# Projection phase: key normalisation moved from VectorE's rope step to an in-place ScalarE scaling one unit later, with new semaphore ordering

A Trainium2 kernel in raw Bass, reviewed for correctness before it was run.

## The reference

~~~python
import numpy as np
import jax
import jax.numpy as jnp
def _softmax(x, axis=-1):
    return jax.nn.softmax(x, axis=axis)
def _gelu(x):
    return jax.nn.gelu(x, approximate=True)
def _silu(x):
    return jax.nn.silu(x)
def _sigmoid(x):
    return jax.nn.sigmoid(x)
def _layernorm(x, axis=-1, eps=1e-05):
    m = jnp.mean(x, axis=axis, keepdims=True)
    v = jnp.var(x, axis=axis, keepdims=True)
    return (x - m) / jnp.sqrt(v + eps)
def _scatter_add(tgt, idx, src, axis=0):
    return tgt.at[idx].add(src)
def _segment_sum(src, seg, n):
    return jax.ops.segment_sum(src, seg, n)
kernel_name = 'mk_cond_resid_d2_seqx_r8_217b00'
def setup_inputs(seed: int=0):
    np.random.seed(seed)
    _w = jnp.asarray
    def _rec_inputs():
        import jax
        import jax.numpy as jnp
        _rk = jax.random.key(seed)
        x = -0.0005207 + 1.001 * jax.random.normal(jax.random.fold_in(_rk, 1), (32, 32, 512), jnp.float32)
        _lenS = 32 - jax.random.randint(jax.random.fold_in(_rk, 7), (32,), 0, max(1, 32 // 4) + 1, jnp.int32)
        _lenS2 = 32 - jax.random.randint(jax.random.fold_in(_rk, 8), (32,), 0, max(1, 32 // 4) + 1, jnp.int32)
        itok_Bx16_0_63 = jax.random.randint(jax.random.fold_in(_rk, 11), (32, 16), 0, 64, jnp.int32)
        itok_B_207_1644 = jax.random.randint(jax.random.fold_in(_rk, 12), (32,), 207, 1645, jnp.int32)
        itok_B_0_15 = jax.random.randint(jax.random.fold_in(_rk, 13), (32,), 0, 16, jnp.int32)
        return (x, itok_Bx16_0_63, itok_B_207_1644, itok_B_0_15)
    x, itok_Bx16_0_63, itok_B_207_1644, itok_B_0_15 = _rec_inputs()
    def _L0_cond_setup():
        import jax, jax.numpy as jnp
        import numpy as np
        B, S, HID = (4, 128, 512)
        D, HQ, HK = (128, 32, 8)
        PAGES, PSIZE, NPP = (64, 32, 16)
        THETA = 10000.0
        EPS = 1e-06
        SCALE = 1.0 / float(np.sqrt(D))
        def _rmsnorm(t, w):
            var = jnp.mean(t * t, axis=-1, keepdims=True)
            return t * jax.lax.rsqrt(var + EPS) * w
        def _rope(t, pos):
            inv_freq = 1.0 / THETA ** (jnp.arange(0, D, 2, dtype=jnp.float32) / D)
            freqs = pos[..., None].astype(jnp.float32) * inv_freq
            cos = jnp.cos(freqs)[:, :, None, :]
            sin = jnp.sin(freqs)[:, :, None, :]
            t1, t2 = (t[..., :D // 2], t[..., D // 2:])
            return jnp.concatenate([t1 * cos - t2 * sin, t2 * cos + t1 * sin], axis=-1)
        key = jax.random.key(seed)
        ks = jax.random.split(key, 10)
        x = jax.random.normal(ks[0], (B, S, HID), jnp.float32)
        Wq = jax.random.normal(ks[1], (HQ * D, HID), jnp.float32) * 0.02
        Wk = jax.random.normal(ks[2], (HK * D, HID), jnp.float32) * 0.02
        Wv = jax.random.normal(ks[3], (HK * D, HID), jnp.float32) * 0.02
        Wo = jax.random.normal(ks[4], (HID, HQ * D), jnp.float32) * 0.02
        q_norm_w = jax.random.uniform(ks[5], (D,), jnp.float32)
        k_norm_w = jax.random.uniform(ks[6], (D,), jnp.float32)
        k_cache = jax.random.normal(ks[7], (PAGES, PSIZE, HK, D), jnp.float32)
        v_cache = jax.random.normal(ks[8], (PAGES, PSIZE, HK, D), jnp.float32)
        block_table = jnp.arange(B * NPP, dtype=jnp.int32).reshape(B, NPP)
        cache_seqlens = jax.random.randint(ks[9], (B,), 0, 475).astype(jnp.int32)
        return dict(x=x, Wq=Wq, Wk=Wk, Wv=Wv, Wo=Wo, q_norm_w=q_norm_w, k_norm_w=k_norm_w, k_cache=k_cache, v_cache=v_cache, block_table=block_table, cache_seqlens=cache_seqlens)
    _L0_cond_all = _L0_cond_setup()
    _L0_cond_in = {k: v for k, v in _L0_cond_all.items() if k in ('Wq', 'Wk', 'Wv', 'Wo', 'q_norm_w', 'k_norm_w', 'k_cache', 'v_cache')}
    del _L0_cond_all
    def _L1_cond_setup():
        import jax, jax.numpy as jnp
        import numpy as np
        B, C, T = (64, 32, 512)
        S, D = (16, 32)
        key = jax.random.key(seed)
        k1, k2, k3 = jax.random.split(key, 3)
        x = jax.random.normal(k1, (B, C, T), dtype=jnp.float32)
        condition = jax.random.randint(k2, (B,), 0, S, dtype=jnp.int64)
        bound = float(np.sqrt(6.0 / C))
        weights = jax.random.uniform(k3, (S, C, D), dtype=jnp.float32, minval=-bound, maxval=bound)
        return {'x': x, 'condition': condition, 'weights': weights}
    _L1_cond_all = _L1_cond_setup()
    _L1_cond_in = {k: v for k, v in _L1_cond_all.items() if k in ('weights',)}
    del _L1_cond_all
    return {'x': x, 'itok_Bx16_0_63': itok_Bx16_0_63, 'itok_B_207_1644': itok_B_207_1644, 'itok_B_0_15': itok_B_0_15, 'L0_cond_Wq': _L0_cond_in['Wq'], 'L0_cond_Wk': _L0_cond_in['Wk'], 'L0_cond_Wv': _L0_cond_in['Wv'], 'L0_cond_Wo': _L0_cond_in['Wo'], 'L0_cond_q_norm_w': _L0_cond_in['q_norm_w'], 'L0_cond_k_norm_w': _L0_cond_in['k_norm_w'], 'L0_cond_k_cache': _L0_cond_in['k_cache'], 'L0_cond_v_cache': _L0_cond_in['v_cache'], 'L1_cond_weights': _L1_cond_in['weights']}
def reference(x, itok_Bx16_0_63, itok_B_207_1644, itok_B_0_15, L0_cond_Wq, L0_cond_Wk, L0_cond_Wv, L0_cond_Wo, L0_cond_q_norm_w, L0_cond_k_norm_w, L0_cond_k_cache, L0_cond_v_cache, L1_cond_weights):
    import jax
    import jax.numpy as jnp
    def _L0_cond_ref(x, Wq, Wk, Wv, Wo, q_norm_w, k_norm_w, k_cache, v_cache, block_table, cache_seqlens):
        import jax, jax.numpy as jnp
        import numpy as np
        B, S, HID = (4, 128, 512)
        D, HQ, HK = (128, 32, 8)
        PAGES, PSIZE, NPP = (64, 32, 16)
        THETA = 10000.0
        EPS = 1e-06
        SCALE = 1.0 / float(np.sqrt(D))
        def _rmsnorm(t, w):
            var = jnp.mean(t * t, axis=-1, keepdims=True)
            return t * jax.lax.rsqrt(var + EPS) * w
        def _rope(t, pos):
            inv_freq = 1.0 / THETA ** (jnp.arange(0, D, 2, dtype=jnp.float32) / D)
            freqs = pos[..., None].astype(jnp.float32) * inv_freq
            cos = jnp.cos(freqs)[:, :, None, :]
            sin = jnp.sin(freqs)[:, :, None, :]
            t1, t2 = (t[..., :D // 2], t[..., D // 2:])
            return jnp.concatenate([t1 * cos - t2 * sin, t2 * cos + t1 * sin], axis=-1)
        bsz, seqlen, _ = x.shape
        q = jnp.einsum('bsd,ed->bse', x, Wq).reshape(bsz, seqlen, HQ, D)
        k = jnp.einsum('bsd,ed->bse', x, Wk).reshape(bsz, seqlen, HK, D)
        v = jnp.einsum('bsd,ed->bse', x, Wv).reshape(bsz, seqlen, HK, D)
        q = _rmsnorm(q, q_norm_w)
        k = _rmsnorm(k, k_norm_w)
        pos = cache_seqlens[:, None] + jnp.arange(seqlen)[None, :]
        q = _rope(q, pos)
        k = _rope(k, pos)
        L = NPP * PSIZE
        kc = k_cache[block_table].reshape(bsz, L, HK, D)
        vc = v_cache[block_table].reshape(bsz, L, HK, D)
        k_all = jnp.concatenate([kc, k], axis=1)
        v_all = jnp.concatenate([vc, v], axis=1)
        valid_c = jnp.arange(L)[None, :] < cache_seqlens[:, None]
        valid = jnp.concatenate([valid_c, jnp.ones((bsz, seqlen), dtype=bool)], axis=1)
        rep = HQ // HK
        k_all = jnp.repeat(k_all, rep, axis=2)
        v_all = jnp.repeat(v_all, rep, axis=2)
        scores = jnp.einsum('bqhd,bkhd->bhqk', q, k_all) * SCALE
        scores = jnp.where(valid[:, None, None, :], scores, -1e+30)
        probs = jax.nn.softmax(scores, axis=-1)
        o = jnp.einsum('bhqk,bkhd->bqhd', probs, v_all)
        o = o.reshape(bsz, seqlen, HQ * D)
        return jnp.einsum('bse,de->bsd', o, Wo)
    def _L1_cond_ref(x, condition, weights):
        import jax, jax.numpy as jnp
        import numpy as np
        B, C, T = (64, 32, 512)
        S, D = (16, 32)
        W = weights[condition]
        return jnp.einsum('bct,bcd->bdt', x, W)
    x = x + _L0_cond_ref(x, L0_cond_Wq, L0_cond_Wk, L0_cond_Wv, L0_cond_Wo, L0_cond_q_norm_w, L0_cond_k_norm_w, L0_cond_k_cache, L0_cond_v_cache, itok_Bx16_0_63, itok_B_207_1644)
    x = x + _L1_cond_ref(x, itok_B_0_15, L1_cond_weights)
    return x
_drawn_inputs = setup_inputs
def setup_inputs(seed=0):
    import zlib
    import numpy as np
    out = dict(_drawn_inputs(seed))
    spreads = {}
    factors = {'L0_cond_Wk': 8.0,
     'L0_cond_Wv': 8.0,
     'L0_cond_k_norm_w': 8.0,
     'L0_cond_k_cache': 4.297,
     'L0_cond_v_cache': 3.16}
    for name, (base, spread) in spreads.items():
        noise = np.random.default_rng([zlib.crc32(name.encode()), seed]).standard_normal(out[name].shape)
        drawn = base * np.exp(spread * noise) if base else spread * noise
        out[name] = jnp.asarray(drawn.astype(out[name].dtype))
    for name, factor in factors.items():
        out[name] = (out[name] * factor).astype(out[name].dtype)
    return out
~~~

## The kernel before

This version passed the check below.

Parts that the change does not touch are left out, as marked.

~~~python
from contextlib import ExitStack
import numpy as np
import concourse.bass as bass
from concourse import mybir
F32 = mybir.dt.float32
F32R = mybir.dt.float32r
I32 = mybir.dt.int32
ALU = mybir.AluOpType
ACT = mybir.ActivationFunctionType
AX = mybir.AxisListType
P = 128
B, S, HID = 32, 32, 512
D, HQ, HK = 128, 32, 8
R = HQ // HK
PAGES, PSIZE, NPP = 64, 32, 16
CACHED = NPP * PSIZE
KEYS = CACHED + S
HALF = KEYS // 2
NPG = NPP + 1
PLACES = NPP + 2
TOK = B * S
TILES = TOK // P
BT = P // S
KC = HID // P
NC_ = 512
CHUNKS = 2 * HK * D // NC_ + HQ * D // NC_
EPS = 1e-6
SCALE = 1.0 / float(np.sqrt(D))
MASKED = -1e30
UNITS = B * HK
KEPT = 2
HI_AT = (1, 3, 4, 5)
LO_AT = (2, 4, 5, 6)
GATHER_LAG = 6
GATHER_AT = (1, 3, 5, 6)
ATTN_IN = 16 * (3 + BT)
VCH = CACHED // P
TRIP = 16
MAGIC = 1.5 * 2.0 ** 23
# ... lines 40 to 42 left out
class Unit:
    def __init__(self, base, j):
        self.base, self.j = base, j
    def back(self, n):
        return Unit(self.base, self.j - n)
    def n(self, plus=0):
        return self.base + (self.j + plus)
    def static(self):
        return isinstance(self.base, int)
    def within(self, end):
        return not self.static() or 0 <= self.n() < end
    def slot(self, k):
        return self.j % k
# ... lines 56 to 62 left out
class Scope:
    def __init__(self, nc):
        self.nc, self.ctx = nc, ExitStack()
    def sb(self, name, shape, dt=F32):
        return self.ctx.enter_context(self.nc.sbuf_tensor(name, shape, dt))
    def ps(self, name, shape, dt=F32):
        return self.ctx.enter_context(self.nc.psum_tensor(name, shape, dt))
    def sem(self, name):
        return self.ctx.enter_context(self.nc.semaphore(name))
# ... lines 72 to 109 left out
def page_numbers(nc, table, b):
    return nc.values_load_multi_w_load_instructions(table[0:1, bass.ds(b * NPP, NPP)], engines=(mybir.EngineType.SP,),
                                                    min_val=0, max_val=PAGES - 1,
                                                    skip_runtime_bounds_check_because="a page number is below PAGES, and the DMA that uses it is checked")[1]
def gather_values(nc, sh, v_c, par, chunks):
    for c in chunks:
# ... lines 116 to 123 left out
def load_fresh_v(nc, sh, v_f, par, b):
    src = v_f[bass.ds(b, 1)].rearrange("o s (k e d) -> s e (o k) d", e=2, d=D)
    for odd in range(2):
        nc.sync.dma_start(sh.v_fresh[odd * S:(odd + 1) * S, par, :, :], src[:, odd, :, :]).then_inc(sh.vf_in[par], 16)
def heads4(ap):
    return ap.rearrange("p (h d) -> p h d", d=D)
def project(nc, sh, xT, w_all, seq_tile, seq, inv_freq, sidx, q_w, k_w, pages, page_of_chunk, kT, v_c, iota, ident_d, kq_f, v_f):
    s = Scope(nc)
    sb, sem = s.sb, s.sem
    with s.ctx:
# ... lines 134 to 139 left out
        TD, TH = TILES * D, TILES * D // 2
# ... lines 141 to 151 left out
        ang = part(k1, 0, TH, [TILES], "td")
        turn = part(k1, TH, TH, [TILES], "td")
        sin_t = part(k1, 2 * TH, TH, [TILES], "td")
        cos_t = part(k1, 3 * TH, TH, [TILES], "td")
        rope_c = part(v1, 0, 2 * TD, [2, TILES], "qtd")
        rope_s = part(v1, 2 * TD, 2 * TD, [2, TILES], "qtd")
        sq = part(spare, 0, 2 * NC_, [2], "sn")
        raw = part(spare, 2 * NC_, 2 * NC_, [2], "sn")
        m1 = part(spare, 4 * NC_, 2 * NC_, [2], "sn")
        m2 = part(spare, 6 * NC_, 2 * NC_, [2], "sn")
        rp = part(spare, 8 * NC_, 4 * NC_, [4], "sn")
        outb = part(spare, 12 * NC_, 4 * NC_, [4], "sn")
        page_f = sb("page_f", [P, B * VCH])
        ss = sb("ss", [P, 2, 4])
        ms = sb("ms", [P, 2, 4])
        k_rs = sb("k_rs", [P, 2, 4])
        q_rs = sh.q_rs
        minus_half = sb("minus_half", [P, 4])
        QP = [s.ps(f"QP{i}", [P, NC_]) for i in range(4)]
        TP = [s.ps(f"TP{i}", [P, NC_]) for i in range(4)]
        x_in, w0_in = [sem(f"x_in{k}") for k in range(KC)], [sem(f"w0_in{k}") for k in range(KC)]
        small_in, ident_in, page_cast = sem("small_in"), sem("ident_in"), sem("page_cast")
        w_in = [sem("w_in0"), sem("w_in1")]
        x_hi_done, x_split = sem("x_hi_done"), sem("x_split")
        w0_hi_done, w0_split = sem("w0_hi_done"), sem("w0_split")
        w_hi_done, w_split = sem("w_hi_done"), sem("w_split")
        tab, trig = sem("tab"), sem("trig")
        mm_done, qp_read, m1_done = sem("mm_done"), sem("qp_read"), sem("m1_done")
        sq_done = sem("sq_done")
        ss_done, ms_done, rs_done = sem("ss_done"), sem("ms_done"), sem("rs_done")
        m2_done, add_done, rp_done = sem("m2_done"), sem("add_done"), sem("rp_done")
        t_done, t_evac = sem("t_done"), sem("t_evac")
        out_sent = sh.kqv_sent
        const_set, table_step = sem("const_set"), sem("table_step")
        KU = 2 * TILES
        NU = CHUNKS * TILES
        def kind(u):
            if not u.static():
                return "q"
            return "v" if u.n() < KU else "k" if u.n() < 2 * KU else "q"
        def turned(u):
            return u.n(-KU)
        def run(eng, step, lag):
            pairs = NU // TRIP
            for pair in range(2):
                for j in range(TRIP):
                    step(Unit(pair * TRIP, j))
            with eng.Fori(2, pairs - 1) as pair:
                for j in range(TRIP):
                    step(Unit(pair * TRIP, j))
            for j in range(TRIP + lag):
                step(Unit((pairs - 1) * TRIP, j))
        block = s.ctx.enter_context(nc.Block())
        @block.sync
        def _(sp):
            for k in range(KC):
                sp.dma_start(x_raw[:, k, :], xT[:, k, :]).then_inc(x_in[k], 16)
                sp.dma_start(w_raw[:, 0, k, :], w_all[0][:, k, :]).then_inc(w0_in[k], 16)
            for bl in range(BT):
                src = seq_tile[bl * TILES:(bl + 1) * TILES].partition_broadcast(S)
                sp.dma_start(pos_i[bl * S:(bl + 1) * S, :], src).then_inc(small_in, 16)
# ... lines 213 to 224 left out
            def early_pages(u):
                b, n = (u.n() - TRIP) // 8, u.j % 8 * 2
                if n == 0:
                    if b == 0:
                        sp.wait_ge(sh.attn_in, ATTN_IN)
                        sp.wait_ge(x_split, KC)
                    else:
                        sp.wait_ge(tab, 2)
                    early_page[:] = page_numbers(nc, sh.table, b)
                for i in (n, n + 1):
                    sp.dma_start(sh.k_raw[:, b, 1 + i, :], kT[bass.ds(early_page[i], 1)].rearrange("o d c -> d (o c)")).then_inc(sh.k_in[b], 16)
            def step(u):
                if u.static() and TRIP <= u.n() < 2 * TRIP:
                    early_pages(u)
                if u.slot(TILES) == 2 and (not u.static() or u.n() // TILES + 2 < CHUNKS):
                    chunk = Unit(u.base // TILES, u.j // TILES)
                    slot = (u.j // TILES) % 2
                    if chunk.static() and chunk.n() == 0:
                        sp.wait_ge(w0_split, KC)
                    wait(sp, w_split, chunk.n())
                    sp.dma_start(w_raw[:, slot, :, :], w_all[bass.ds(chunk.n(2), 1)].rearrange("o p k n -> p (o k) n")).then_inc(w_in[slot], 16)
                v = u.back(2)
                if not v.within(NU):
                    return
                o = v.slot(4)
                wait(sp, t_evac, v.n(1))
                tile = v.j % TILES
                if kind(v) == "v":
                    chunk = v.n() // TILES
                    dst = v_f[tile * P:(tile + 1) * P, chunk * NC_:(chunk + 1) * NC_]
                    src = outb[:, o, :]
                else:
                    col = (v.base // TILES + (v.j // TILES - 2)) * P
                    dst = kq_f[tile * BT:(tile + 1) * BT, :, bass.ds(col, P)].rearrange("b d c -> d b c")
                    src = outb[:, o, :].rearrange("p (b c) -> p b c", b=BT)
                sp.dma_start(dst, src).then_inc(out_sent[o], 16)
                if v.static() and v.n() == NU - TILES + 3:
                    sp.wait_ge(out_sent[0], 16 * ((NU - TILES) // 4 + 1))
                    for b in range(2):
                        load_fresh(nc, sh, kq_f, b, b)
# ... lines 265 to 267 left out
        def _(pe):
            for k in range(KC):
                def products(x, w, **flags):
                    for t in range(4):
                        mm = nc.tensor.matmul(QP[t][:, :], x[:, k, t * P:(t + 1) * P], w[:, 0, k, :], **flags)
                        if flags["stop"]:
                            mm.then_inc(mm_done, 1)
                pe.wait_ge(x_hi_done, k + 1)
                pe.wait_ge(w0_hi_done, k + 1)
                products(x_hi, w_hi, start=k == 0, stop=False)
                pe.wait_ge(x_split, k + 1)
                products(x_lo, w_hi, start=False, stop=False)
                pe.wait_ge(w0_split, k + 1)
                products(x_hi, w_lo, start=False, stop=k == KC - 1)
            def step(u):
                if u.within(NU) and not (u.static() and u.n() < 4):
                    if u.slot(TILES) == 0:
                        wait(pe, w_split, u.base // TILES + u.j // TILES)
                    wait(pe, qp_read, u.n(-3))
                    tile, slot = u.j % TILES, (u.j // TILES) % 2
                    cols = slice(tile * P, (tile + 1) * P)
                    bank = QP[u.slot(4)]
                    for k in range(KC):
                        nc.tensor.matmul(bank[:, :], x_hi[:, k, cols], w_hi[:, slot, k, :], start=(k == 0), stop=False)
                        nc.tensor.matmul(bank[:, :], x_hi[:, k, cols], w_lo[:, slot, k, :], start=False, stop=False)
                        mm = nc.tensor.matmul(bank[:, :], x_lo[:, k, cols], w_hi[:, slot, k, :], start=False, stop=(k == KC - 1))
                    mm.then_inc(mm_done, 1)
                v = u.back(2)
                if v.within(NU) and kind(v) != "v":
                    if v.static() and v.n() == KU:
                        pe.wait_ge(ident_in, 16)
                    wait(pe, rp_done, turned(v) + 1)
                    wait(pe, t_evac, v.n(-3))
                    for h in range(4):
                        tr = nc.tensor.transpose(TP[v.slot(4)][:, h * P:(h + 1) * P], rp[:, v.slot(4), h * D:(h + 1) * D], ident[:, :])
                    tr.then_inc(t_done, 1)
            run(pe, step, 2)
        @block.scalar
        def _(act):
            for k in range(KC):
                act.wait_ge(x_in[k], 16)
                nc.scalar.copy(x_hi[:, k, :], x_raw[:, k, :]).then_inc(x_hi_done, 1)
                act.wait_ge(w0_in[k], 16)
                nc.scalar.copy(w_hi[:, 0, k, :], w_raw[:, 0, k, :]).then_inc(w0_hi_done, 1)
            def step(u):
                if u.static() and u.n() == 4:
                    act.wait_ge(tab, 1)
                    nc.scalar.activation(sin_t, sin_t, ACT.Sin).then_inc(trig, 1)
                    nc.scalar.activation(cos_t, cos_t, ACT.Sin).then_inc(trig, 1)
                if u.within(NU):
                    bank = QP[u.slot(4)]
                    wait(act, mm_done, u.n(1))
                    if kind(u) == "v":
                        o = u.slot(4)
                        wait(act, out_sent[o], u.n(-o) * 4)
                        nc.scalar.copy(outb[:, o, :], bank[:, :]).then_inc(qp_read, 1)
                    else:
                        wait(act, ss_done, turned(u) - 1)
                        nc.scalar.activation(sq[:, u.slot(2), :], bank[:, :], ACT.Square).then_inc(sq_done, 1)
                        wait(act, m1_done, turned(u) - 1)
                        wait(act, m2_done, turned(u) - 1)
                        nc.scalar.copy(raw[:, u.slot(2), :], bank[:, :]).then_inc(qp_read, 1)
                v = u.back(2)
                if v.within(NU):
                    if kind(v) == "v":
                        wait(act, qp_read, v.n(1))
                        act.sem_inc(t_evac, 1)
                    else:
                        o = v.slot(4)
                        wait(act, t_done, turned(v) + 1)
                        wait(act, out_sent[o], v.n(-o) * 4)
                        dst = outb[:, o, :].rearrange("p (b r s) -> p r b s", b=BT, r=4)
                        src = TP[v.slot(4)][:, :].rearrange("p (r b s) -> p r b s", b=BT, r=4)
                        nc.scalar.copy(dst, src).then_inc(t_evac, 1)
                nxt, tile = Unit(u.base // TILES, u.j // TILES + 1), u.j % TILES
                if tile in HI_AT and (not nxt.static() or nxt.n() < CHUNKS):
                    slot, k = nxt.j % 2, HI_AT.index(tile)
                    if k == 0:
                        wait(act, w_in[slot], (nxt.base // 2 + (nxt.j // 2 + slot)) * 16)
                    nc.scalar.copy(w_hi[:, slot, k, :], w_raw[:, slot, k, :]).then_inc(w_hi_done, 1)
            run(act, step, 2)
        @block.gpsimd
        def _(pool):
            nc.gpsimd.memset(minus_half[:, :], -0.5).then_inc(const_set, 1)
            pool.wait_ge(const_set, 1)
            def step(u):
                if kind(u) == "v":
                    return
                n, p2, qk = turned(u), u.slot(2), int(kind(u) == "k")
                tile = u.j % TILES
                wait(pool, qp_read, u.n(1))
                wait(pool, rp_done, n - 1)
                r, o = heads4(raw[:, p2, :]), heads4(m2[:, p2, :])
                for half in range(2):
                    a, c = half * 64, (1 - half) * 64
                    tt = nc.gpsimd.tensor_tensor(o[:, :, a:a + 64], r[:, :, c:c + 64],
                                                 rope_s[:, qk, tile:tile + 1, a:a + 64].to_broadcast([P, 4, 64]), ALU.mult)
                tt.then_inc(m2_done, 1)
                wait(pool, ms_done, n + 1)
                if qk:
                    rs = k_rs[:, p2, :]
                else:
                    rs = q_rs[:, tile, bass.ds((u.base // TILES + (u.j // TILES - 4)) * 4, 4)]
                nc.gpsimd.tensor_tensor(rs, ms[:, p2, :], minus_half[:, :], ALU.pow).then_inc(rs_done, 1)
            pool.wait_ge(sh.rows_done, 1)
            place_rows(nc, sh, 0, 0)
            pool.wait_ge(sh.row_set, 1)
            pool.wait_ge(tab, 2)
            gather_values(nc, sh, v_c, 0, range(VCH))
            run(pool, step, 0)
        @block.vector
        def _(dve):
            link = [0]
            def then(ins):
                link[0] += 1
                ins.then_inc(table_step, 1)
                dve.wait_ge(table_step, link[0])
            for k in range(KC):
                dve.wait_ge(x_hi_done, k + 1)
                nc.vector.tensor_tensor(x_lo[:, k, :], x_raw[:, k, :], x_hi[:, k, :].bitcast(F32), ALU.subtract).then_inc(x_split, 1)
                dve.wait_ge(w0_hi_done, k + 1)
                nc.vector.tensor_tensor(w_lo[:, 0, k, :], w_raw[:, 0, k, :], w_hi[:, 0, k, :].bitcast(F32), ALU.subtract).then_inc(w0_split, 1)
            dve.wait_ge(small_in, 16 * (BT + 4))
            then(nc.vector.tensor_copy(pos_f[:, :], pos_i[:, :]))
            then(nc.vector.tensor_scalar(pos_f[:, :], pos_f[:, :], sh.slot_of_p[:, :], None, ALU.add))
            then(nc.vector.tensor_tensor(ang[:, :, :], pos_f[:, :].unsqueeze(2).to_broadcast([P, TILES, D // 2]),
                                         inv[:, :].unsqueeze(1).to_broadcast([P, TILES, D // 2]), ALU.mult))
            for t, off in ((sin_t, 0.0), (cos_t, 0.25)):
                then(nc.vector.tensor_scalar(turn[:, :, :], ang[:, :, :], 1 / (2 * np.pi), off, ALU.mult, ALU.add))
                then(nc.vector.tensor_scalar(turn[:, :, :], turn[:, :, :], MAGIC, MAGIC, ALU.add, ALU.subtract))
                then(nc.vector.scalar_tensor_tensor(t[:, :, :], turn[:, :, :], -PI2_A, ang[:, :, :], ALU.mult, ALU.add))
                then(nc.vector.scalar_tensor_tensor(t[:, :, :], turn[:, :, :], -PI2_B, t[:, :, :], ALU.mult, ALU.add))
                then(nc.vector.scalar_tensor_tensor(t[:, :, :], turn[:, :, :], -PI2_C, t[:, :, :], ALU.mult, ALU.add))
                if off:
                    then(nc.vector.tensor_scalar(t[:, :, :], t[:, :, :], float(np.pi / 2), None, ALU.add))
                then(nc.vector.tensor_scalar(t[:, :, :], t[:, :, :], 3.1415925, -3.1415925, ALU.min, ALU.max))
            nc.vector.memset(ms[:, :, :], 0.0).then_inc(tab, 1)
            dve.wait_ge(sh.attn_in, ATTN_IN)
            nc.vector.tensor_scalar(page_f[:, :], sh.page_i[:, :], float(PSIZE), sh.slot_of_p[:, :], ALU.mult, ALU.add).then_inc(page_cast, 1)
            dve.wait_ge(page_cast, 1)
            nc.vector.tensor_copy(sh.v_row[:, :], page_f[:, :]).then_inc(sh.rows_done, 1)
            def rope_tables():
                dve.wait_ge(trig, 2)
                for qk in range(2):
                    w1 = wb[:, qk:qk + 1, 0:64].to_broadcast([P, TILES, 64])
                    w2 = wb[:, qk:qk + 1, 64:128].to_broadcast([P, TILES, 64])
                    nc.vector.tensor_tensor(rope_c[:, qk, :, 0:64], cos_t[:, :, :], w1, ALU.mult)
                    nc.vector.tensor_tensor(rope_c[:, qk, :, 64:128], cos_t[:, :, :], w2, ALU.mult)
                    nc.vector.scalar_tensor_tensor(rope_s[:, qk, :, 0:64], sin_t[:, :, :], -1.0, w2, ALU.mult, ALU.mult)
                    last = nc.vector.tensor_tensor(rope_s[:, qk, :, 64:128], sin_t[:, :, :], w1, ALU.mult)
                last.then_inc(tab, 1)
                dve.wait_ge(tab, 2)
            def step(u):
                if u.static() and u.n() == 6:
                    rope_tables()
                p2, tile = u.slot(2), u.j % TILES
                nxt = Unit(u.base // TILES, u.j // TILES + 1)
                if tile in LO_AT and (not nxt.static() or nxt.n() < CHUNKS):
                    slot, k = nxt.j % 2, LO_AT.index(tile)
                    wait(dve, w_hi_done, nxt.n(-1) * KC + (k + 1))
                    ins = nc.vector.tensor_tensor(w_lo[:, slot, k, :], w_raw[:, slot, k, :], w_hi[:, slot, k, :].bitcast(F32), ALU.subtract)
                    if k == KC - 1:
                        ins.then_inc(w_split, 1)
                if kind(u) == "v":
                    return
                n, qk = turned(u), int(kind(u) == "k")
                wait(dve, sq_done, n + 1)
                wait(dve, rs_done, n - 1)
                nc.vector.reduce_sum(ss[:, p2, :], heads4(sq[:, p2, :]), AX.X).then_inc(ss_done, 1)
                wait(dve, ss_done, n + 1)
                nc.vector.tensor_scalar(ms[:, p2, :], ss[:, p2, :], 1.0 / D, EPS, ALU.mult, ALU.add).then_inc(ms_done, 1)
                wait(dve, qp_read, u.n(1))
                wait(dve, rp_done, n - 1)
                nc.vector.tensor_tensor(heads4(m1[:, p2, :]), heads4(raw[:, p2, :]),
                                        rope_c[:, qk, tile:tile + 1, :].to_broadcast([P, 4, D]), ALU.mult).then_inc(m1_done, 1)
                wait(dve, m2_done, n + 1)
                wait(dve, m1_done, n + 1)
                wait(dve, t_done, n - 3)
                if qk:
                    nc.vector.tensor_tensor(m1[:, p2, :], m1[:, p2, :], m2[:, p2, :], ALU.add).then_inc(add_done, 1)
                    wait(dve, add_done, n + 1)
                    wait(dve, rs_done, n + 1)
                    nc.vector.tensor_tensor(heads4(rp[:, u.slot(4), :]), heads4(m1[:, p2, :]),
                                            k_rs[:, p2, :].unsqueeze(2).to_broadcast([P, 4, D]), ALU.mult).then_inc(rp_done, 1)
                else:
                    nc.vector.tensor_tensor(rp[:, u.slot(4), :], m1[:, p2, :], m2[:, p2, :], ALU.add).then_inc(rp_done, 1)
            run(dve, step, 0)
def attend(nc, sh, late, kT, v_c, kq_f, v_f, o_f, woT):
    s = Scope(nc)
    sb, sem = s.sb, s.sem
    with s.ctx:
        NS = 4
        k_raw, v_raw, ident, q_scale = sh.k_raw, sh.v_raw, sh.ident, sh.q_scale
        k_in, v_in = sh.k_in, sh.v_in
        v_fresh, q_raw = sh.v_fresh, sh.q_raw
        k_hi = sb("k_hi", [P, NS, KEYS], F32R)
        k_lo = sb("k_lo", [P, NS, KEYS], F32R)
        q_hi = sb("q_hi", [P, NS, P], F32R)
        q_lo = sb("q_lo", [P, NS, P], F32R)
        seq_f = sb("seq_f", [P, B])
        mask = sb("mask", [P, S + KEYS])
        score = sb("score", [P, 2, KEYS])
        prob = sb("prob", [P, NS, KEYS])
        pn = sb("pn", [P, NS, KEYS])
        top_s = sb("top_s", [P, NS])
        nbias = sb("nbias", [P, NS])
        total = sb("total", [P, NS])
        rtotal = sb("rtotal", [P, NS])
        pT = sb("pT", [P, 2, CACHED])
        pT_fresh = sb("pT_fresh", [2 * S, 2, P])
        o_out = late.o_out
        SP_ = [s.ps(f"scores{i}", [P, 2, 512]) for i in range(2)]
        TPa = s.ps("probsT", [P, 5 * P + 384])
        OP = s.ps("outT", [P, 2, 512])
        seq_cast, mask_zero = sem("seq_cast"), sem("mask_zero")
        pool_passed, dve_passed = sem("pool_passed"), sem("dve_passed")
# ... lines 484 to 533 left out
        @block.tensor
        def _(pe):
            def step(u):
                if u.within(UNITS):
                    p2, p4 = u.slot(2), u.slot(NS)
                    wait(pe, klo_done, u.n(1))
                    wait(pe, khi_done, u.n(1))
                    wait(pe, qlo_done, u.n(1))
                    wait(pe, max_done, u.n(-1))
                    for half in range(2):
                        ks = slice(half * HALF, (half + 1) * HALF)
                        out = SP_[p2][:, half, 0:HALF]
                        nc.tensor.matmul(out, q_hi[:, p4, :], k_hi[:, p4, ks], start=True, stop=False)
                        nc.tensor.matmul(out, q_hi[:, p4, :], k_lo[:, p4, ks], start=False, stop=False)
                        mm = nc.tensor.matmul(out, q_lo[:, p4, :], k_hi[:, p4, ks], start=False, stop=True)
                    mm.then_inc(s_done, 1)
                v = u.back(3)
                if v.within(UNITS):
                    wait(pe, pn_done, v.n(1))
                    wait(pe, pt_evac, v.n())
                    at = v.slot(2) * S
                    for c in range(4):
# ... lines 556 to 560 left out
                    tr.then_inc(pt_done, 1)
                w = u.back(4)
                if w.within(UNITS):
                    par, h = (w.j // HK) % 2, w.j % HK
                    hd = slice(h * D, (h + 1) * D)
                    if h == 0:
                        wait(pe, v_in[par], trips(w) * (16 * VCH))
                        wait(pe, vf_in[par], trips(w) * 32)
                    wait(pe, pt_evac, w.n(1))
                    wait(pe, o_evac, w.n(-1))
                    out = OP[:, w.slot(2), 0:P]
                    for c in range(4):
                        nc.tensor.matmul(out, v_raw[:, par, c, hd], pT[:, w.slot(2), c * P:(c + 1) * P], start=(c == 0), stop=False)
                    wait(pe, fresh_evac, w.n(2 - w.slot(2)))
                    rows = slice(w.slot(2) * S, (w.slot(2) + 1) * S)
                    nc.tensor.matmul(out, v_fresh[rows, par, h // 2, :], pT_fresh[rows, (w.j // 2) % 2, :], start=False, stop=True).then_inc(pv_done, 1)
            run(pe, step, 4)
        @block.scalar
        def _(act):
            def step(u):
                v = u.back(3)
                if v.within(UNITS):
                    wait(act, pt_done, v.n(1))
                    if v.slot(2) == 1:
# ... lines 585 to 587 left out
                    nc.scalar.copy(pT[:, v.slot(2), :], TPa[:, 0:4 * P]).then_inc(pt_evac, 1)
                if u.within(UNITS):
                    wait(act, bias_done, u.n(1))
                    wait(act, pn_done, u.n(-3))
                    nc.scalar.activation(prob[:, u.slot(NS), :], score[:, u.slot(2), :], ACT.Exp,
                                         bias=nbias[:, u.slot(NS):u.slot(NS) + 1], scale=q_scale[:, bass.ds(u.n(), 1)],
                                         accum_out=total[:, u.slot(NS):u.slot(NS) + 1]).then_inc(exp_done, 1)
                w = u.back(4)
                if w.within(UNITS):
                    par, h = (w.j // HK) % 2, w.j % HK
                    if h == KEPT:
                        wait(act, o_sent[par], trips(w, 0) * 16)
                    wait(act, pv_done, w.n(1))
                    if w.static() and w.n() == 0:
                        for o in range(4):
                            act.wait_ge(sh.kqv_sent[o], 16 * CHUNKS * TILES // 4)
                    if h < KEPT:
                        dst = sh.o_raw[:, h, bass.ds(batch(w), 1), :].rearrange("p o c -> p (o c)")
                    else:
                        dst = o_out[:, par, (h - KEPT) * P:(h - KEPT + 1) * P]
                    nc.scalar.copy(dst, OP[:, w.slot(2), 0:P]).then_inc(o_evac, 1)
            run(act, step, 4)
        @block.gpsimd
        def _(pool):
            def step(u):
                if u.within(UNITS):
                    par, h, p4 = (u.j // HK) % 2, u.j % HK, u.slot(NS)
                    landed = [(k_in[par], trips(u) * (16 * PLACES))] if h == 0 else []
                    waits(pool, pool_passed, landed + [(s_done, u.n(-3)), (klo_done, u.n(-3))])
                    nc.gpsimd.tensor_scalar(k_hi[:, p4, :].rearrange("p (n c) -> p n c", c=PSIZE),
                                            k_raw[:, par, places(h), h * PSIZE:(h + 1) * PSIZE], 1.0, 1.0, ALU.mult, ALU.mult).then_inc(khi_done, 1)
                x = u.back(GATHER_LAG)
                if x.within(UNITS - HK) and x.j % HK in (0,) + GATHER_AT:
                    h, par = x.j % HK, (x.j // HK + 1) % 2
                    b = batch(x) + 1
                    if h == 0:
                        wait(pool, pv_done, x.n())
                        place_rows(nc, sh, b, par)
                    else:
                        waits(pool, pool_passed, [(sh.row_set, b + 1), (pv_done, x.n(-h))])
                        gather_values(nc, sh, v_c, par, (GATHER_AT.index(h),))
                v = u.back(4)
                if v.within(UNITS):
                    waits(pool, pool_passed, [(rec_done, v.n(1)), (pt_done, v.n(-2))])
                    nc.gpsimd.tensor_scalar(pn[:, v.slot(NS), :], prob[:, v.slot(NS), :], rtotal[:, v.slot(NS):v.slot(NS) + 1], 1.0,
                                            ALU.mult, ALU.mult).then_inc(pn_done, 1)
            run(pool, step, 4, straight_end=True)
        @block.vector
        def _(dve):
# ... lines 637 to 642 left out
            def move_scales():
                qs = q_scale[:, :].rearrange("p (t b k) -> p t b k", b=BT, k=HK)
                qr = sh.q_rs[:, :, :].rearrange("p t (k r) -> p t k r", r=R)
                for bl in range(BT):
                    for r in range(R):
                        last = nc.vector.tensor_scalar(qs[r * S:(r + 1) * S, :, bl, :], qr[bl * S:(bl + 1) * S, :, :, r], SCALE, None, ALU.mult)
                last.then_inc(scale_moved, 1)
                dve.wait_ge(scale_moved, 1)
                nc.vector.tensor_scalar(sh.q_nscale[:, :], q_scale[:, :], -1.0, None, ALU.mult).then_inc(scale_moved, 1)
                dve.wait_ge(scale_moved, 2)
            def split_first_weight():
# ... lines 654 to 657 left out
            def step(u):
                if u.static() and u.n() == 1:
                    move_scales()
                if u.static() and u.n() == UNITS + 2:
                    split_first_weight()
                if u.within(UNITS):
                    par, h, p4 = (u.j // HK) % 2, u.j % HK, u.slot(NS)
                    if h == 0:
# ... lines 666 to 673 left out
                    nc.vector.tensor_tensor(q_lo[:, p4, :], q_raw[:, par, h * P:(h + 1) * P], q_hi[:, p4, :].bitcast(F32), ALU.subtract).then_inc(qlo_done, 1)
                v = u.back(2)
                if v.within(UNITS):
                    par, h, p4 = (v.j // HK) % 2, v.j % HK, v.slot(NS)
                    if h == 0:
                        wait(dve, max_done, v.n())
                        nc.vector.tensor_scalar(mask[:, S:S + CACHED], sh.key[:, :], seq_f[:, bass.ds(batch(v), 1)], MASKED,
                                                ALU.is_ge, ALU.mult).then_inc(mask_done, 1)
                    masked = [(mask_done, batch(v) + 1)] if h == 0 else []
                    waits(dve, dve_passed, masked + [(s_done, v.n(1)), (exp_done, v.n(-1))])
# ... lines 684 to 692 left out
                if v.within(UNITS):
                    p4 = v.slot(NS)
                    wait(dve, max_done, v.n(1))
                    nc.vector.tensor_tensor(nbias[:, p4:p4 + 1], top_s[:, p4:p4 + 1], sh.q_nscale[:, bass.ds(v.n(), 1)], ALU.mult).then_inc(bias_done, 1)
            run(dve, step, 3)
            dve.wait_ge(o_evac, UNITS - HK + 1)
# ... lines 699 to 703 left out
def finish(nc, sh, late, x_tok, woT, cond, mix, o_f, out):
    s = Scope(nc)
    sb, sem = s.sb, s.sem
    with s.ctx:
# ... lines 708 to 716 left out
        Y = [s.ps(f"Y{i}", [P, HID]) for i in range(TILES)]
# ... lines 718 to 753 left out
        @block.gpsimd
        def _(pool):
            nc.gpsimd.memset(blocks[:, :, :], 0.0).then_inc(zeroed, 1)
        @block.vector
        def _(dve):
            def step(u):
# ... lines 760 to 767 left out
                hi, lo = (t[p2].rearrange("p (b s) -> p b s", s=S) for t in (o_hi, o_lo))
                nc.vector.tensor_copy(w_hi[p2][:, :], w_raw[:, par, r, :]).then_inc(whi_done, 1)
                nc.vector.tensor_copy(hi, src).then_inc(ohi_done, 1)
                wait(dve, whi_done, u.n())
# ... lines 772 to 776 left out
            for t in range(TILES + 2):
                if t < TILES:
                    dve.wait_ge(tile_done, (HQ - 1) * TILES + t + 1)
                    nc.vector.tensor_tensor(x_sb[:, t, :], x_sb[:, t, :], Y[t][:, :], ALU.add).then_inc(res_done, 1)
                if t >= 2:
                    dve.wait_ge(mix_done, t - 1)
                    nc.vector.tensor_tensor(y_sb[:, t - 2, :], x_sb[:, t - 2, :], Y[t - 2][:, :], ALU.add).then_inc(y_done, 1)
        @block.tensor
        def _(pe):
            def step(u):
                p2 = u.slot(2)
                first = u.static() and u.n() == 0
                wait(pe, parts_done, u.n())
                for t in range(TILES):
                    cols = slice(t * P, (t + 1) * P)
                    nc.tensor.matmul(Y[t][:, :], o_hi[p2][:, cols], w_hi[p2][:, :], start=first, stop=False, skip_group_check=True)
                    nc.tensor.matmul(Y[t][:, :], o_hi[p2][:, cols], w_lo[p2][:, :], start=False, stop=False, skip_group_check=True)
                    nc.tensor.matmul(Y[t][:, :], o_lo[p2][:, cols], w_hi[p2][:, :], start=False, stop=True, skip_group_check=True).then_inc(tile_done, 1)
            run(pe, step)
            pe.wait_ge(mix_in, 16 * B)
            for t in range(TILES):
                pe.wait_ge(res_done, t + 1)
                nc.tensor.matmul(Y[t][:, :], blocks[:, t, :], x_sb[:, t, :], start=True, stop=True).then_inc(mix_done, 1)
def program(nc, xT, x_tok, w_all, woT, seq, seq_tile, pages, page_of_chunk, cond, q_w, k_w, kT, v_c, mix, inv_freq, sidx, iota, eye, out):
    kq_f = nc.dram_tensor("kq_fresh", [B, D, HK * S + HK * P], F32).ap()
    v_f = nc.dram_tensor("v_fresh_all", [B, S, HK * D], F32).ap()
    o_f = nc.dram_tensor("heads_out", [B, D, (HK - KEPT) * P], F32).ap()
# ... lines 804 to 810 left out
def kernel(**inputs):
# ... lines 812 to 839 left out
    args = [nc.dram_tensor(f"in_{k}", v.shape, mybir.dt.from_np(v.dtype), kind="ExternalInput").ap() for k, v in arrays.items()]
    out = nc.dram_tensor("out_y", [TOK, HID], F32, kind="ExternalOutput").ap()
# ... lines 842 to 845 left out
~~~

## The change

The change relieves VectorE in the projection loop. For key units, VectorE now only adds the two rope halves into `rp`, exactly as it does for query units. ScalarE then multiplies each head's 128 columns in place by its reciprocal RMS from `k_rs`, one unit behind the main step. A new semaphore `k_scaled` tells TensorE that a key tile may be transposed and tells GpSimd that a `k_rs` slot may be rewritten, and `add_done` disappears.

~~~diff
--- before.py
+++ after.py
@@ -178,9 +178,9 @@
         tab, trig = sem("tab"), sem("trig")
         mm_done, qp_read, m1_done = sem("mm_done"), sem("qp_read"), sem("m1_done")
         sq_done = sem("sq_done")
         ss_done, ms_done, rs_done = sem("ss_done"), sem("ms_done"), sem("rs_done")
-        m2_done, add_done, rp_done = sem("m2_done"), sem("add_done"), sem("rp_done")
+        m2_done, rp_done, k_scaled = sem("m2_done"), sem("rp_done"), sem("k_scaled")
         t_done, t_evac = sem("t_done"), sem("t_evac")
         out_sent = sh.kqv_sent
         const_set, table_step = sem("const_set"), sem("table_step")
         KU = 2 * TILES
@@ -295,9 +295,9 @@
                 v = u.back(2)
                 if v.within(NU) and kind(v) != "v":
                     if v.static() and v.n() == KU:
                         pe.wait_ge(ident_in, 16)
-                    wait(pe, rp_done, turned(v) + 1)
+                    wait(pe, rp_done if kind(v) == "q" else k_scaled, turned(v) + 1)
                     wait(pe, t_evac, v.n(-3))
                     for h in range(4):
                         tr = nc.tensor.transpose(TP[v.slot(4)][:, h * P:(h + 1) * P], rp[:, v.slot(4), h * D:(h + 1) * D], ident[:, :])
                     tr.then_inc(t_done, 1)
@@ -326,8 +326,16 @@
                         nc.scalar.activation(sq[:, u.slot(2), :], bank[:, :], ACT.Square).then_inc(sq_done, 1)
                         wait(act, m1_done, turned(u) - 1)
                         wait(act, m2_done, turned(u) - 1)
                         nc.scalar.copy(raw[:, u.slot(2), :], bank[:, :]).then_inc(qp_read, 1)
+                z = u.back(1)
+                if z.static() and z.within(NU) and kind(z) == "k":
+                    wait(act, rp_done, turned(z) + 1)
+                    wait(act, rs_done, turned(z) + 1)
+                    for h in range(4):
+                        row = rp[:, z.slot(4), h * D:(h + 1) * D]
+                        ins = nc.scalar.activation(row, row, ACT.Copy, scale=k_rs[:, z.slot(2), h:h + 1])
+                    ins.then_inc(k_scaled, 1)
                 v = u.back(2)
                 if v.within(NU):
                     if kind(v) == "v":
                         wait(act, qp_read, v.n(1))
@@ -365,8 +373,9 @@
                 tt.then_inc(m2_done, 1)
                 wait(pool, ms_done, n + 1)
                 if qk:
                     rs = k_rs[:, p2, :]
+                    wait(pool, k_scaled, n - 1)
                 else:
                     rs = q_rs[:, tile, bass.ds((u.base // TILES + (u.j // TILES - 4)) * 4, 4)]
                 nc.gpsimd.tensor_tensor(rs, ms[:, p2, :], minus_half[:, :], ALU.pow).then_inc(rs_done, 1)
             pool.wait_ge(sh.rows_done, 1)
@@ -442,16 +451,9 @@
                                         rope_c[:, qk, tile:tile + 1, :].to_broadcast([P, 4, D]), ALU.mult).then_inc(m1_done, 1)
                 wait(dve, m2_done, n + 1)
                 wait(dve, m1_done, n + 1)
                 wait(dve, t_done, n - 3)
-                if qk:
-                    nc.vector.tensor_tensor(m1[:, p2, :], m1[:, p2, :], m2[:, p2, :], ALU.add).then_inc(add_done, 1)
-                    wait(dve, add_done, n + 1)
-                    wait(dve, rs_done, n + 1)
-                    nc.vector.tensor_tensor(heads4(rp[:, u.slot(4), :]), heads4(m1[:, p2, :]),
-                                            k_rs[:, p2, :].unsqueeze(2).to_broadcast([P, 4, D]), ALU.mult).then_inc(rp_done, 1)
-                else:
-                    nc.vector.tensor_tensor(rp[:, u.slot(4), :], m1[:, p2, :], m2[:, p2, :], ALU.add).then_inc(rp_done, 1)
+                nc.vector.tensor_tensor(rp[:, u.slot(4), :], m1[:, p2, :], m2[:, p2, :], ALU.add).then_inc(rp_done, 1)
             run(dve, step, 0)
 def attend(nc, sh, late, kT, v_c, kq_f, v_f, o_f, woT):
     s = Scope(nc)
     sb, sem = s.sb, s.sem
~~~

## The check

The check is the build for the chip, then a run in the instruction-level simulator with its race detector on. The run must end, and the outputs must be finite and agree with the reference within bounds. The ways it can end:

A. it passes
B. a data race: two accesses to the same memory (SBUF, PSUM or DRAM) that nothing orders, a PSUM bank conflict among them
C. a semaphore race: a wait that different increments can meet, or an increment or clear that is not ordered with a wait and can change what the wait sees
D. deadlock or hang: instructions wait on each other for ever, whether the build finds the cycle, the simulator stops, or the run times out
E. NaN or inf turns up in an output or on the way
F. wrong values: finite, but they differ from the reference by more than the check allows
G. a read of memory that was never written or still holds another tile's data, or an access out of bounds
H. the build refuses the kernel: no space, an operand or instruction that the hardware rules do not allow, or a check of the builder such as low-precision accumulation
I. the chip stops the program with an error

## The review, before the run

**Unit numbering.** `TILES` is 8, `CHUNKS` is 12 and `NU` is 96. Units 0–15 are values, 16–31 keys and 32–95 queries. `run` emits pairs 0 and 1 as straight code (units 0–31), then `eng.Fori(2, pairs - 1)` for pairs 2–4, then the last pair straight. Inside the Fori, `base` is not an int. `back(n)` keeps `base` and only lowers `j`, so a lagged unit reached from the first loop trip is never `static()`.

**The pair 1 to Fori boundary (least trusted).** Every lagged consumer of a key unit must handle unit 31 from inside the Fori, and one that lags by two units must handle unit 30 there as well.

- ScalarE guards the scaling with `if z.static() and z.within(NU) and kind(z) == "k"`, where `z = u.back(1)`. Straight code reaches u = 31, so z covers 16–30. Unit 31 would be z at u = 32, but that is trip 2 with j = 0 and `z.static()` is False. It is never scaled, and `k_scaled` ends at 15, not 16.
- TensorE uses `rp_done if kind(v) == "q" else k_scaled` with `v = u.back(2)`. Straight code covers v = 16–29. Units 30 and 31 come at j = 0 and 1 of the loop, where `kind` returns "q" for anything not static. They therefore wait on `rp_done` at 15 and 16, which is only VectorE's unscaled sum.

**Unit 30, `rp` slot 2.** ScalarE rewrites the slot in place at its step u = 31, after `rp_done` ≥ 15 and `rs_done` ≥ 15. TensorE transposes the same slot at its step u = 32, after `rp_done` ≥ 15, `t_evac` ≥ 27, `qp_read` ≥ 29 and `w_split` ≥ 4.

An indirect order was looked for. VectorE's `rp_done` 15 depends on `qp_read` 31, ScalarE's raw copy of unit 30, which precedes the scaling. `t_evac` 27 and `qp_read` 29 are earlier still. ScalarE's part of the weight splits needed for chunk 4 comes from tiles 1–5 of chunk 3, also before ScalarE's step 31.

In the other direction, ScalarE's latest `t_done` wait before that scaling is for unit 28, value 13. Nothing puts the transpose before or after the write. Both become eligible at about the same moment, since both hang on `rp_done` 15.

**Unit 31.** It is transposed unscaled. Key heads 4–7 of batches 28–31 would lack their reciprocal RMS, roughly 1/3.6 given the enlarged `Wk`. Values would be wrong but finite. That shows only at the final comparison, after the unit 30 conflict.

**Checked and found safe.**
- Units 16–29: rope add → `rp_done` → scaling → `k_scaled` n+1 → transpose is a complete chain.
- `rp` reuse for those units: VectorE waits `t_done` n-3, and the transpose itself followed the scaling.
- `k_rs` has two slots. GpSimd's `wait(pool, k_scaled, n - 1)` covers the scaling of key n-2. The largest such wait is 14, so a total of 15 satisfies it.
- `m1` and `m2` reuse: the `rp_done` n-1 waits still mean the add that read them is done.
- Deadlock: ScalarE at u needs `rp_done` and `rs_done` of u-1. These need its own step u-1, plus `k_scaled` from earlier steps. Its `t_done` wait for u-2 needs scaling done at step u-1. TensorE's largest `k_scaled` wait is 14. No cycle, and no wait beyond the total.
- ScalarE feeds `w_hi` at tiles 1, 3, 4, 5 and VectorE consumes at 2, 4, 5, 6. The extra one-unit wait does not close a loop.
- `k_scaled` has one incrementing engine and monotone waits, so no semaphore ambiguity. The increment on the last of four in-order activations follows the file's existing habit.
- `ACT.Copy` with a [P, 1] fp32 scale in SBUF fits the ACTIVATE form; input and output are the same fp32 access pattern.
- No NaN source: `rp` is written before every read.

**Chances.** A 2%, B 83%, C 1%, D 2%, E 1%, F 8%, G 1%, H 2%, I 0%.

Forecast: B

## The result

The version failed with a data race.

~~~text
RaceCondition: Single-core race (core 0)
WRITE(o_raw) without proper synchronization with prior op READ(o_raw) which is PE instruction #453, but this WRITE is only synchronized with PE instructions through #436.
Prior Instruction I-1133 :  PE Matmult wait:S[t_evac]>=R[PE_tmp_1130] out=[dt.float32@TP2_set:[[512, 128], [1, 128]]] in=[dt.float32@ident_set:[[128, 128], [1, 128]], dt.float32@o_raw_set+5120:[[8192, 128], [1, 128]]] start_tensor_calc=True stop_tensor_calc=True is_transpose=True tile_size=(128, 128) tile_position=(0, 0) 
Current Instruction I-2129 : ACT Activation wait:S[rs_done]>=15 out=[dt.float32@o_raw_set+5120:[[8192, 128], [1, 128]]] in=[dt.float32@o_raw_set+5120:[[8192, 128], [1, 128]], 0, dt.float32@k_rs_set:[[8, 128], [1, 1]], 0] func=ActivationFunctionType.Copy 
~~~

## The repair

A later version passed the same check. Against the failing version:

~~~diff
--- before.py
+++ after.py
@@ -290,19 +290,23 @@
                     for k in range(KC):
                         nc.tensor.matmul(bank[:, :], x_hi[:, k, cols], w_hi[:, slot, k, :], start=(k == 0), stop=False)
                         nc.tensor.matmul(bank[:, :], x_hi[:, k, cols], w_lo[:, slot, k, :], start=False, stop=False)
                         mm = nc.tensor.matmul(bank[:, :], x_lo[:, k, cols], w_hi[:, slot, k, :], start=False, stop=(k == KC - 1))
                     mm.then_inc(mm_done, 1)
                 v = u.back(2)
                 if v.within(NU) and kind(v) != "v":
                     if v.static() and v.n() == KU:
                         pe.wait_ge(ident_in, 16)
-                    wait(pe, rp_done if kind(v) == "q" else k_scaled, turned(v) + 1)
+                    if kind(v) == "q":
+                        wait(pe, k_scaled, KU)
+                        wait(pe, rp_done, turned(v) + 1)
+                    else:
+                        wait(pe, k_scaled, turned(v) + 1)
                     wait(pe, t_evac, v.n(-3))
                     for h in range(4):
                         tr = nc.tensor.transpose(TP[v.slot(4)][:, h * P:(h + 1) * P], rp[:, v.slot(4), h * D:(h + 1) * D], ident[:, :])
                     tr.then_inc(t_done, 1)
             run(pe, step, 2)
         @block.scalar
         def _(act):
             for k in range(KC):
                 act.wait_ge(x_in[k], 16)
@@ -321,20 +325,22 @@
                         o = u.slot(4)
                         wait(act, out_sent[o], u.n(-o) * 4)
                         nc.scalar.copy(outb[:, o, :], bank[:, :]).then_inc(qp_read, 1)
                     else:
                         wait(act, ss_done, turned(u) - 1)
                         nc.scalar.activation(sq[:, u.slot(2), :], bank[:, :], ACT.Square).then_inc(sq_done, 1)
                         wait(act, m1_done, turned(u) - 1)
                         wait(act, m2_done, turned(u) - 1)
                         nc.scalar.copy(raw[:, u.slot(2), :], bank[:, :]).then_inc(qp_read, 1)
-                z = u.back(1)
-                if z.static() and z.within(NU) and kind(z) == "k":
+                last_k = u.static() and u.n() == 2 * KU - 1
+                for z in (u.back(1), u)[:1 + last_k]:
+                    if not z.static() or not z.within(NU) or kind(z) != "k":
+                        continue
                     wait(act, rp_done, turned(z) + 1)
                     wait(act, rs_done, turned(z) + 1)
                     for h in range(4):
                         row = rp[:, z.slot(4), h * D:(h + 1) * D]
                         ins = nc.scalar.activation(row, row, ACT.Copy, scale=k_rs[:, z.slot(2), h:h + 1])
                     ins.then_inc(k_scaled, 1)
                 v = u.back(2)
                 if v.within(NU):
                     if kind(v) == "v":
~~~

## Which parts matter

Each of these was run through the same check:

- only the part of the repair at lines 299 to 299 (from `wait(pe, rp_done if kind(v) == "q" else k_scaled, turned(v) + 1)`) of the failing version: deadlocked ("DeadlockException: Deadlock detected! / simulate(): machine quiescent with 5 timeline(s) still parked — deadlock: /   core 0 I-1129: parked on SemWait { wait: SyncWait { sync_type: semaphore, id: 151, ant_name: Some("k_scaled"), wait_mode: sem_ge_imm, wait_value: Some(16), wait_reg: None }, receive_overhead_ns: 12 }")
- only the part of the repair at lines 330 to 331 (from `z = u.back(1)`) of the failing version: failed with a data race, as before

## Why

**The fault.** A lagged unit loses its build-time number at the boundary between the straight code and the loop. `run` emits units 0–31 straight and then opens `eng.Fori(2, pairs - 1)`. `back(n)` only lowers `j`, so inside the loop key units 30 and 31 have a non-integer `base`. `kind` then returns "q" and `static()` is false. Two changed lines meet this.

- ScalarE: `if z.static() and z.within(NU) and kind(z) == "k":` with `z = u.back(1)`. Straight code reaches u = 31, so z runs over 16–30. Unit 31 would be z at u = 32, in the loop, where the test fails. `k_scaled` ends at 15.
- TensorE: `wait(pe, rp_done if kind(v) == "q" else k_scaled, turned(v) + 1)` with `v = u.back(2)`. Units 30 and 31 come up at j = 0 and 1 of the first trip and wait on `rp_done`, the unscaled sum.

**The message.** The write waits `S[rs_done]>=15`, so `turned(z)` is 14 and z is unit 30. `rp` starts at 8·512 = 4096 and slot 2 adds 1024, which gives `o_raw_set+5120`, head 0. The transpose writes `TP2_set` and waits on a register, so it is loop code.

Count TensorE matmuls and transposes from 1. The opening products are 48, units 4–31 give 28·12 = 336, and the transposes of units 16–28 give 13·4 = 52. That totals 436, the last matmul of unit 31. ScalarE reached that point through `wait(act, mm_done, u.n(1))` at 32. Four transposes of unit 29 and twelve matmuls of unit 32 follow, so #453 is the first transpose of unit 30. ScalarE's in-place write of unit 30 is ordered only up to #436, and nothing makes the transpose wait for the write. In this run the read came first.

**The repair.** Both parts are needed, as the runs of parts show.

- The TensorE part alone deadlocked. In TensorE's code order, `wait(pe, k_scaled, KU)` first stands before the transposes of unit 30 in the first trip. On ScalarE, the scaling of unit 30 stands in the straight code before its loop and gives the 15th increment. No later instruction gives a 16th. I-1129, parked on `k_scaled` at 16, therefore waits for an increment that was never emitted. This agrees with the count of 15.
- The ScalarE part alone still raced. It scales unit 31 through `last_k`, but for units 30 and 31 TensorE still waits on `rp_done` and not on `k_scaled`.

Together they cure the fault. ScalarE scales both units 30 and 31 in its step 31, and TensorE's loop starts transposing only after all 16 scalings. For later query units that wait is already met. The `else` branch keeps the old key wait, `wait(pe, rp_done, turned(v) + 1)` is the old query wait, and the `continue` line is the old guard inverted.

**Not settled.** Unit 31 was never scaled in the failing version, so key heads 4–7 of batches 28–31 would lack their reciprocal RMS. The run stopped at the race, so the size of the output error was not run. The instruction pair of the second racing run is not printed, and only one of the five parked timelines is shown.

## On a chip

It would do harm on a chip. The Trainium skill's "Trainium Architecture — The Big Picture" says the engines run in parallel and are synchronised only through semaphores, so unit 30's key tile could be transposed unscaled or partly scaled. By the code alone, unit 31 is never scaled in any timing, so its keys would be wrong on every run.

## The review in hindsight

The review was right, in the letter and in the place. The deciding step was to number the lagged units across the start of the Fori: "Straight code covers v = 16–29. Units 30 and 31 come at j = 0 and 1 of the loop, where `kind` returns "q" for anything not static." It then searched both directions for an indirect order before calling the pair unordered. The tool names the same pair, unit 30 in `rp` slot 2. The review's count of 15 increments agrees with the deadlock of the half repair.

One omission does not change the verdict. For ScalarE's order after TensorE the review named the latest `t_done` wait, at 13 for unit 28, which is correct, and no other wait on TensorE. A later link is `wait(act, mm_done, u.n(1))` in ScalarE's own step 31, value 32, and that is the tool's #436. It still lies before the transposes of unit 30, but a search for an indirect order should include it.

The remark that both sides become eligible "at about the same moment" was not worked out. ScalarE also waits `rs_done` 15 and TensorE first issues unit 32's matmuls. The run shows only that the read came first.

## What to carry to other kernels

When a loop is split into straight code and a runtime loop, list the units that a lagged consumer still owes when the runtime loop begins. A test such as `static()` or `kind` may answer differently for them than for the same units in straight code. When work moves to another engine and gets a new semaphore, count its increments against the units that need it, and check that every reader of the rewritten buffer is ordered after the rewrite, by a wait on the new semaphore or through a chain of other waits. Fix producer and consumer together: here either half alone failed, one by deadlock and one by the same kind of race.
